# Rescheduling the MLP stages and the interaction copies within a step across the tensor, vector and scalar engines

A Trainium2 kernel in raw Bass, reviewed for correctness before it was run.

## The reference

~~~python
import numpy as np
import jax
import jax.numpy as jnp
def _softmax(x, axis=-1):
    return jax.nn.softmax(x, axis=axis)
def _gelu(x):
    return jax.nn.gelu(x, approximate=True)
def _silu(x):
    return jax.nn.silu(x)
def _sigmoid(x):
    return jax.nn.sigmoid(x)
def _layernorm(x, axis=-1, eps=1e-05):
    m = jnp.mean(x, axis=axis, keepdims=True)
    v = jnp.var(x, axis=axis, keepdims=True)
    return (x - m) / jnp.sqrt(v + eps)
def _scatter_add(tgt, idx, src, axis=0):
    return tgt.at[idx].add(src)
def _segment_sum(src, seg, n):
    return jax.ops.segment_sum(src, seg, n)
kernel_name = 'mk_dlrm_tower_d1_rec_r8_2fca9b'
def setup_inputs(seed: int=0):
    np.random.seed(seed)
    _w = jnp.asarray
    def _rec_inputs():
        import jax
        import jax.numpy as jnp
        _tk = jax.random.key(seed)
        dense_ctx = jax.random.normal(jax.random.fold_in(_tk, 190), (512, 16), jnp.float32)
        ids = jnp.stack([jax.random.randint(jax.random.fold_in(_tk, 200 + f), (512,), 0, v, jnp.int32) for f, v in enumerate([12500, 1000, 1000, 1250, 12500, 12500, 12500, 1000, 12500, 1000, 1250, 1250, 1000, 1250, 1000, 1000, 12500, 1250, 12500, 1250, 12500, 1250, 1250, 1000, 1000, 1250, 1250, 1250, 1250, 1250, 1000, 1000])], axis=1)
        tbl_0 = 0.05 * jax.random.normal(jax.random.fold_in(_tk, 500 + 0), (12500, 256), jnp.float32)
        tbl_1 = 0.05 * jax.random.normal(jax.random.fold_in(_tk, 500 + 1), (1000, 256), jnp.float32)
        tbl_2 = 0.05 * jax.random.normal(jax.random.fold_in(_tk, 500 + 2), (1000, 256), jnp.float32)
        tbl_3 = 0.05 * jax.random.normal(jax.random.fold_in(_tk, 500 + 3), (1250, 256), jnp.float32)
        tbl_4 = 0.05 * jax.random.normal(jax.random.fold_in(_tk, 500 + 4), (12500, 256), jnp.float32)
        tbl_5 = 0.05 * jax.random.normal(jax.random.fold_in(_tk, 500 + 5), (12500, 256), jnp.float32)
        tbl_6 = 0.05 * jax.random.normal(jax.random.fold_in(_tk, 500 + 6), (12500, 256), jnp.float32)
        tbl_7 = 0.05 * jax.random.normal(jax.random.fold_in(_tk, 500 + 7), (1000, 256), jnp.float32)
        tbl_8 = 0.05 * jax.random.normal(jax.random.fold_in(_tk, 500 + 8), (12500, 256), jnp.float32)
        tbl_9 = 0.05 * jax.random.normal(jax.random.fold_in(_tk, 500 + 9), (1000, 256), jnp.float32)
        tbl_10 = 0.05 * jax.random.normal(jax.random.fold_in(_tk, 500 + 10), (1250, 256), jnp.float32)
        tbl_11 = 0.05 * jax.random.normal(jax.random.fold_in(_tk, 500 + 11), (1250, 256), jnp.float32)
        tbl_12 = 0.05 * jax.random.normal(jax.random.fold_in(_tk, 500 + 12), (1000, 256), jnp.float32)
        tbl_13 = 0.05 * jax.random.normal(jax.random.fold_in(_tk, 500 + 13), (1250, 256), jnp.float32)
        tbl_14 = 0.05 * jax.random.normal(jax.random.fold_in(_tk, 500 + 14), (1000, 256), jnp.float32)
        tbl_15 = 0.05 * jax.random.normal(jax.random.fold_in(_tk, 500 + 15), (1000, 256), jnp.float32)
        tbl_16 = 0.05 * jax.random.normal(jax.random.fold_in(_tk, 500 + 16), (12500, 256), jnp.float32)
        tbl_17 = 0.05 * jax.random.normal(jax.random.fold_in(_tk, 500 + 17), (1250, 256), jnp.float32)
        tbl_18 = 0.05 * jax.random.normal(jax.random.fold_in(_tk, 500 + 18), (12500, 256), jnp.float32)
        tbl_19 = 0.05 * jax.random.normal(jax.random.fold_in(_tk, 500 + 19), (1250, 256), jnp.float32)
        tbl_20 = 0.05 * jax.random.normal(jax.random.fold_in(_tk, 500 + 20), (12500, 256), jnp.float32)
        tbl_21 = 0.05 * jax.random.normal(jax.random.fold_in(_tk, 500 + 21), (1250, 256), jnp.float32)
        tbl_22 = 0.05 * jax.random.normal(jax.random.fold_in(_tk, 500 + 22), (1250, 256), jnp.float32)
        tbl_23 = 0.05 * jax.random.normal(jax.random.fold_in(_tk, 500 + 23), (1000, 256), jnp.float32)
        tbl_24 = 0.05 * jax.random.normal(jax.random.fold_in(_tk, 500 + 24), (1000, 256), jnp.float32)
        tbl_25 = 0.05 * jax.random.normal(jax.random.fold_in(_tk, 500 + 25), (1250, 256), jnp.float32)
        tbl_26 = 0.05 * jax.random.normal(jax.random.fold_in(_tk, 500 + 26), (1250, 256), jnp.float32)
        tbl_27 = 0.05 * jax.random.normal(jax.random.fold_in(_tk, 500 + 27), (1250, 256), jnp.float32)
        tbl_28 = 0.05 * jax.random.normal(jax.random.fold_in(_tk, 500 + 28), (1250, 256), jnp.float32)
        tbl_29 = 0.05 * jax.random.normal(jax.random.fold_in(_tk, 500 + 29), (1250, 256), jnp.float32)
        tbl_30 = 0.05 * jax.random.normal(jax.random.fold_in(_tk, 500 + 30), (1000, 256), jnp.float32)
        tbl_31 = 0.05 * jax.random.normal(jax.random.fold_in(_tk, 500 + 31), (1000, 256), jnp.float32)
        _rk = jax.random.fold_in(_tk, 7)
        W_top1 = 0.0441942 * jax.random.normal(jax.random.fold_in(_tk, 801), (512, 512), jnp.float32)
        W_top2 = 0.0441942 * jax.random.normal(jax.random.fold_in(_tk, 802), (512, 256), jnp.float32)
        W_top3 = 0.0625 * jax.random.normal(jax.random.fold_in(_tk, 803), (256, 1), jnp.float32)
        b_top1 = jnp.zeros((512,), jnp.float32)
        b_top2 = jnp.zeros((256,), jnp.float32)
        return (dense_ctx, ids, tbl_0, tbl_1, tbl_2, tbl_3, tbl_4, tbl_5, tbl_6, tbl_7, tbl_8, tbl_9, tbl_10, tbl_11, tbl_12, tbl_13, tbl_14, tbl_15, tbl_16, tbl_17, tbl_18, tbl_19, tbl_20, tbl_21, tbl_22, tbl_23, tbl_24, tbl_25, tbl_26, tbl_27, tbl_28, tbl_29, tbl_30, tbl_31, W_top1, b_top1, W_top2, b_top2, W_top3)
    dense_ctx, ids, tbl_0, tbl_1, tbl_2, tbl_3, tbl_4, tbl_5, tbl_6, tbl_7, tbl_8, tbl_9, tbl_10, tbl_11, tbl_12, tbl_13, tbl_14, tbl_15, tbl_16, tbl_17, tbl_18, tbl_19, tbl_20, tbl_21, tbl_22, tbl_23, tbl_24, tbl_25, tbl_26, tbl_27, tbl_28, tbl_29, tbl_30, tbl_31, W_top1, b_top1, W_top2, b_top2, W_top3 = _rec_inputs()
    def _L0_rec_setup():
        import jax, jax.numpy as jnp
        import numpy as np
        B, N, D = (1024, 32, 256)
        key = jax.random.key(seed)
        x = jax.random.normal(key, (B, N, D), dtype=jnp.float32)
        return {'x': x}
    _L0_rec_all = _L0_rec_setup()
    _L0_rec_in = {k: v for k, v in _L0_rec_all.items() if k in ()}
    del _L0_rec_all
    return {'dense_ctx': dense_ctx, 'ids': ids, 'tbl_0': tbl_0, 'tbl_1': tbl_1, 'tbl_2': tbl_2, 'tbl_3': tbl_3, 'tbl_4': tbl_4, 'tbl_5': tbl_5, 'tbl_6': tbl_6, 'tbl_7': tbl_7, 'tbl_8': tbl_8, 'tbl_9': tbl_9, 'tbl_10': tbl_10, 'tbl_11': tbl_11, 'tbl_12': tbl_12, 'tbl_13': tbl_13, 'tbl_14': tbl_14, 'tbl_15': tbl_15, 'tbl_16': tbl_16, 'tbl_17': tbl_17, 'tbl_18': tbl_18, 'tbl_19': tbl_19, 'tbl_20': tbl_20, 'tbl_21': tbl_21, 'tbl_22': tbl_22, 'tbl_23': tbl_23, 'tbl_24': tbl_24, 'tbl_25': tbl_25, 'tbl_26': tbl_26, 'tbl_27': tbl_27, 'tbl_28': tbl_28, 'tbl_29': tbl_29, 'tbl_30': tbl_30, 'tbl_31': tbl_31, 'W_top1': W_top1, 'b_top1': b_top1, 'W_top2': W_top2, 'b_top2': b_top2, 'W_top3': W_top3}
def reference(dense_ctx, ids, tbl_0, tbl_1, tbl_2, tbl_3, tbl_4, tbl_5, tbl_6, tbl_7, tbl_8, tbl_9, tbl_10, tbl_11, tbl_12, tbl_13, tbl_14, tbl_15, tbl_16, tbl_17, tbl_18, tbl_19, tbl_20, tbl_21, tbl_22, tbl_23, tbl_24, tbl_25, tbl_26, tbl_27, tbl_28, tbl_29, tbl_30, tbl_31, W_top1, b_top1, W_top2, b_top2, W_top3):
    import jax
    import jax.numpy as jnp
    def _L0_rec_ref(x):
        import jax, jax.numpy as jnp
        import numpy as np
        B, N, D = (1024, 32, 256)
        b, n, d = x.shape
        iu, ju = jnp.triu_indices(n, k=1)
        dots = jnp.einsum('bnd,bmd->bnm', x, x)
        return dots[:, iu, ju]
    e = jnp.stack([tbl_0[ids[:, 0]], tbl_1[ids[:, 1]], tbl_2[ids[:, 2]], tbl_3[ids[:, 3]], tbl_4[ids[:, 4]], tbl_5[ids[:, 5]], tbl_6[ids[:, 6]], tbl_7[ids[:, 7]], tbl_8[ids[:, 8]], tbl_9[ids[:, 9]], tbl_10[ids[:, 10]], tbl_11[ids[:, 11]], tbl_12[ids[:, 12]], tbl_13[ids[:, 13]], tbl_14[ids[:, 14]], tbl_15[ids[:, 15]], tbl_16[ids[:, 16]], tbl_17[ids[:, 17]], tbl_18[ids[:, 18]], tbl_19[ids[:, 19]], tbl_20[ids[:, 20]], tbl_21[ids[:, 21]], tbl_22[ids[:, 22]], tbl_23[ids[:, 23]], tbl_24[ids[:, 24]], tbl_25[ids[:, 25]], tbl_26[ids[:, 26]], tbl_27[ids[:, 27]], tbl_28[ids[:, 28]], tbl_29[ids[:, 29]], tbl_30[ids[:, 30]], tbl_31[ids[:, 31]]], axis=1)
    z = _L0_rec_ref(e)
    z = z.reshape(z.shape[0], -1)
    h = jnp.concatenate([z, dense_ctx], axis=1)
    h = jnp.maximum(h @ W_top1 + b_top1, 0.0)
    h = jnp.maximum(h @ W_top2 + b_top2, 0.0)
    y = h @ W_top3
    return y
_drawn_inputs = setup_inputs
def setup_inputs(seed=0):
    import zlib
    import numpy as np
    out = dict(_drawn_inputs(seed))
    spreads = {'b_top1': (0.0, 0.1), 'b_top2': (0.0, 0.1)}
    factors = {}
    for name, (base, spread) in spreads.items():
        noise = np.random.default_rng([zlib.crc32(name.encode()), seed]).standard_normal(out[name].shape)
        drawn = base * np.exp(spread * noise) if base else spread * noise
        out[name] = jnp.asarray(drawn.astype(out[name].dtype))
    for name, factor in factors.items():
        out[name] = (out[name] * factor).astype(out[name].dtype)
    return out
~~~

## The kernel before

This version passed the check below.

~~~python
from contextlib import ExitStack
import concourse.bass as bass
from concourse import mybir
F32 = mybir.dt.float32
I32 = mybir.dt.int32
ALU = mybir.AluOpType
ACT = mybir.ActivationFunctionType
P = 128
FIELDS = 32
QUADS = P // FIELDS
BATCH = 512
DIM = 256
CHUNKS = DIM // P
GROUPS = BATCH // QUADS
STEP = 16
PAIRS = STEP // 2
HALF = STEP // 2
STEPS = GROUPS // STEP
BLOCK_STEPS = 2
BLOCK = BLOCK_STEPS * STEP * QUADS
BLOCKS = BATCH // BLOCK
SLOTS = FIELDS // QUADS
H1 = 512
H2 = 256
N1 = H1 // P
N2 = H2 // P
DENSE = 16
def tower_kernel(nc, ids, tables, dense, w1, w2, vectors, y):
    with ExitStack() as ctx:
        def sb(name, shape, dt=F32):
            return ctx.enter_context(nc.sbuf_tensor(name, shape, dt))
        def psum(name, shape):
            return ctx.enter_context(nc.psum_tensor(name, shape, F32))
        def sem(name):
            return ctx.enter_context(nc.semaphore(name))
        ids_sb = sb("ids_sb", [P, GROUPS + 1], I32)
        idx = sb("idx", [P, GROUPS], I32)
        ident = sb("ident", [P, P])
        rows = sb("rows", [P, STEP, DIM])
        xt = sb("xt", [P, 2, 2, DIM])
        z = sb("z", [P, SLOTS, BATCH])
        w1_sb = sb("w1_sb", [P, SLOTS, H1])
        w2_sb = sb("w2_sb", [P, N1, H2])
        vec_sb = sb("vec_sb", [P, N1 + 2 * N2])
        h1 = sb("h1", [P, N1, BLOCK])
        h2 = sb("h2", [P, N2, BLOCK])
        y_row = sb("y_row", [1, BATCH])
        b1 = vec_sb[:, 0:N1]
        b2 = vec_sb[:, N1:N1 + N2]
        w3 = vec_sb[:, N1 + N2:N1 + 2 * N2]
        xt_ps = psum("xt_ps", [P, 2, 2, DIM])
        gram_ps = psum("gram_ps", [P, 2, HALF, P])
        act_ps = psum("act_ps", [P, 4, BLOCK])
        dve_ps = psum("dve_ps", [P, 2, BLOCK])
        h1_ps = [act_ps[:, 0, :], act_ps[:, 1, :], act_ps[:, 2, :], dve_ps[:, 0, :]]
        h2_ps = [act_ps[:, 3, :], dve_ps[:, 1, :]]
        y_ps = act_ps[0:1, 0, :]
        ids_loaded = sem("ids_loaded")
        dense_loaded = sem("dense_loaded")
        w1_loaded = sem("w1_loaded")
        w2_loaded = sem("w2_loaded")
        vec_loaded = sem("vec_loaded")
        idx_ready = sem("idx_ready")
        ident_zeroed = sem("ident_zeroed")
        ident_ready = sem("ident_ready")
        rows_landed = [sem(f"rows_landed_{n}") for n in range(STEP)]
        transposed = sem("transposed")
        xt_dve = sem("xt_dve")
        xt_act = sem("xt_act")
        gram_done = sem("gram_done")
        z_dve = sem("z_dve")
        z_act = sem("z_act")
        h1_done = sem("h1_done")
        h1_act = sem("h1_act")
        h1_dve = sem("h1_dve")
        h2_done = sem("h2_done")
        h2_act = sem("h2_act")
        h2_dve = sem("h2_dve")
        y_done = sem("y_done")
        y_free = sem("y_free")
        y_stored = sem("y_stored")
        z_by_quad = z[:].rearrange("p s (g q) -> p q g s", q=QUADS)
        def copy_dots(copy, quads, first, slot0, count):
            half, at = slot0 // HALF, slot0 % HALF
            for q in quads:
                for jq in range(QUADS):
                    lo = 1 if jq == 0 else 0
                    j0 = FIELDS * q + SLOTS * jq
                    last = copy(
                        z_by_quad[FIELDS * jq:FIELDS * (jq + 1), q, bass.ds(first, count), lo:SLOTS],
                        gram_ps[FIELDS * q:FIELDS * (q + 1), half, at:at + count, j0 + lo:j0 + SLOTS])
            return last
        block = ctx.enter_context(nc.Block())
        @block.sync
        def _(sp):
            sp.dma_start(ids_sb[:], ids).then_inc(ids_loaded, 16)
            sp.wait_ge(transposed, 2)
            sp.dma_start(z[0:FIELDS, 0, :], dense).then_inc(dense_loaded, 16)
            for n in range(SLOTS):
                sp.wait_ge(transposed, n + 3)
                sp.dma_start(w1_sb[:, n, :], w1[:, n, :]).then_inc(w1_loaded, 16)
            sp.wait_ge(transposed, SLOTS + 3)
            sp.dma_start(w2_sb[:], w2.rearrange("(k p) n -> p k n", p=P)).then_inc(w2_loaded, 16)
            sp.wait_ge(y_free, 1 + BLOCKS)
            sp.dma_start(y.rearrange("b o -> o b"), y_row[:]).then_inc(y_stored, 16)
            sp.wait_ge(y_stored, 16)
        @block.gpsimd
        def _(pool):
            nc.gpsimd.memset(ident[:], 0.0).then_inc(ident_zeroed, 1)
            pool.wait_ge(ident_zeroed, 1)
            nc.gpsimd.affine_select(out=ident[:], in_=ident[:], compare_op=ALU.not_equal, fill=1.0,
                                    base=0, pattern=[[-1, P]], channel_multiplier=1).then_inc(ident_ready, 1)
            pool.wait_ge(idx_ready, 1)
            for g in range(GROUPS):
                if g >= STEP:
                    pool.wait_ge(transposed, g - STEP + 1)
                pool.indirect_dma_start(rows[:, g % STEP, :], None, tables,
                                        bass.IndirectOffsetOnAxis(idx[:, g:g + 1], 0)
                                        ).then_inc(rows_landed[g % STEP], 16)
        @block.tensor
        def _(pe):
            def transpose_group(s, n, bank, place):
                pe.wait_ge(rows_landed[n], 16 * (s + 1))
                for k in range(CHUNKS):
                    last = nc.tensor.transpose(xt_ps[:, bank, place, P * k:P * (k + 1)],
                                               rows[:, n, P * k:P * (k + 1)], ident[:])
                last.then_inc(transposed, 1)
            def gram_group(n, bank, place):
                for k in range(CHUNKS):
                    x = xt[:, bank, place, P * k:P * (k + 1)]
                    last = nc.tensor.matmul(gram_ps[:, n // HALF, n % HALF, :], x, x,
                                            start=(k == 0), stop=(k == CHUNKS - 1))
                return last
            def transpose_pair(s, p):
                for place in range(2):
                    transpose_group(s, 2 * p + place, p % 2, place)
            def gram_pair(s, p):
                if p % (HALF // 2) == 0:
                    pe.wait_ge(z_dve, 2 * s + 2 * p // HALF + 1)
                    pe.wait_ge(z_act, 2 * s + 2 * p // HALF + 1)
                pe.wait_ge(xt_act if p % 2 else xt_dve, PAIRS // 2 * s + p // 2 + 1)
                gram_group(2 * p, p % 2, 0)
                gram_group(2 * p + 1, p % 2, 1).then_inc(gram_done, 1)
            def step(s, mlp=None, last=False):
                for p in range(1, PAIRS - last):
                    transpose_pair(s, p)
                    gram_pair(s, p - 1)
                    if mlp and p in mlp:
                        mlp[p]()
                if not last:
                    transpose_pair(s + 1, 0)
                    gram_pair(s, PAIRS - 1)
                    return
                transpose_group(s, STEP - 2, 1, 0)
                gram_pair(s, PAIRS - 2)
                transpose_group(s, STEP - 1, 0, 0)
                pe.wait_ge(xt_act, PAIRS // 2 * (s + 1))
                gram_group(STEP - 2, 1, 0)
                pe.wait_ge(xt_dve, PAIRS // 2 * (s + 1) + 1)
                gram_group(STEP - 1, 0, 0).then_inc(gram_done, 1)
            def h1_part(col, features):
                for m in features:
                    for s in range(SLOTS):
                        last = nc.tensor.matmul(h1_ps[m], w1_sb[:, s, P * m:P * (m + 1)],
                                                z[:, s, bass.ds(col, BLOCK)],
                                                start=(s == 0), stop=(s == SLOTS - 1))
                last.then_inc(h1_done, 1)
            def h2_all(b):
                for m in range(N2):
                    for k in range(N1):
                        if m == 0 and k in (0, N1 - 1):
                            pe.wait_ge(h1_dve if k else h1_act, b + 1)
                        last = nc.tensor.matmul(h2_ps[m], w2_sb[:, k, P * m:P * (m + 1)],
                                                h1[:, k, :], start=(k == 0), stop=(k == N1 - 1))
                    last.then_inc(h2_done, 1)
            def y_all(b):
                for m in range(N2):
                    pe.wait_ge(h2_dve if m else h2_act, b + 1)
                    last = nc.tensor.matmul(y_ps[:, :], w3[:, m:m + 1], h2[:, m, :],
                                            start=(m == 0), stop=(m == N2 - 1))
                last.then_inc(y_done, 1)
            def mlp_stages(b, col, halves):
                def first():
                    pe.wait_ge(z_dve, 2 + halves)
                    pe.wait_ge(z_act, 2 + halves)
                    pe.wait_ge(y_free, b + 1)
                    h1_part(col, range(N1 - 1))
                return {2: first, 3: lambda: h1_part(col, [N1 - 1]),
                        5: lambda: h2_all(b), 7: lambda: y_all(b)}
            pe.wait_ge(ident_ready, 1)
            transpose_pair(0, 0)
            step(0)
            pe.wait_ge(dense_loaded, 16)
            pe.wait_ge(w1_loaded, 16 * SLOTS)
            pe.wait_ge(w2_loaded, 16)
            pe.wait_ge(vec_loaded, 16)
            with pe.Fori(0, BLOCKS - 1) as b:
                step(BLOCK_STEPS * b + 1)
                step(BLOCK_STEPS * b + 2, mlp_stages(b, BLOCK * b, 2 * BLOCK_STEPS * (b + 1)))
            step(STEPS - 1, last=True)
            for _, stage in sorted(mlp_stages(BLOCKS - 1, BATCH - BLOCK, 2 * STEPS).items()):
                stage()
        @block.vector
        def _(dve):
            dve.wait_ge(ids_loaded, 16)
            nc.vector.tensor_tensor(idx[:], ids_sb[:, 0:GROUPS],
                                    ids_sb[:, GROUPS:GROUPS + 1].to_broadcast([P, GROUPS]),
                                    ALU.add).then_inc(idx_ready, 1)
            dve.sem_inc(z_dve, 2)
            dve.sem_inc(y_free, 1)
            def copy_pair(s, p):
                dve.wait_ge(transposed, STEP * s + 2 * p + 2)
                nc.vector.tensor_copy(xt[:, 0], xt_ps[:, 0]).then_inc(xt_dve, 1)
            def dots(s, slot0, count):
                dve.wait_ge(gram_done, PAIRS * s + (slot0 + count) // 2)
                return copy_dots(nc.vector.tensor_copy, (0, 1), STEP * s + slot0, slot0, count)
            def step(s, mlp=None, first=False, last=False):
                for p in range(0, PAIRS, 2):
                    copy_pair(s, p)
                    if p == 0 and not first:
                        dots(s - 1, HALF, HALF).then_inc(z_dve, 1)
                    if mlp and p in mlp:
                        mlp[p]()
                    if p == PAIRS // 2:
                        dots(s, 0, HALF).then_inc(z_dve, 1)
                if last:
                    dots(s, HALF, HALF // 2)
                    dve.wait_ge(transposed, STEP * (s + 1))
                    nc.vector.tensor_copy(xt[:, 0, 0], xt_ps[:, 0, 0]).then_inc(xt_dve, 1)
                    dots(s, HALF + HALF // 2, HALF // 2).then_inc(z_dve, 1)
            def h1_relu(b):
                m = N1 - 1
                dve.wait_ge(h1_done, 2 * b + 2)
                nc.vector.tensor_scalar(h1[:, m, :], h1_ps[m], b1[:, m:m + 1], 0.0,
                                        ALU.add, ALU.max).then_inc(h1_dve, 1)
            def h2_relu(b):
                dve.wait_ge(h2_done, 2 * b + 2)
                nc.vector.tensor_scalar(h2[:, 1, :], h2_ps[1], b2[:, 1:2], 0.0,
                                        ALU.add, ALU.max).then_inc(h2_dve, 1)
            def y_copy(b):
                dve.wait_ge(y_done, b + 1)
                nc.vector.tensor_copy(y_row[:, bass.ts(b, BLOCK)], y_ps).then_inc(y_free, 1)
            def mlp_stages(b):
                def tail():
                    h2_relu(b)
                    y_copy(b)
                return {4: lambda: h1_relu(b), 6: tail}
            step(0, first=True)
            dve.wait_ge(vec_loaded, 16)
            with dve.Fori(0, BLOCKS - 1) as b:
                step(BLOCK_STEPS * b + 1)
                step(BLOCK_STEPS * b + 2, mlp_stages(b))
            step(STEPS - 1, last=True)
            for _, stage in sorted(mlp_stages(BLOCKS - 1).items()):
                stage()
        @block.scalar
        def _(act):
            act.dma_start(vec_sb[:], vectors).then_inc(vec_loaded, 16)
            act.sem_inc(z_act, 2)
            def copy_pair(s, p):
                act.wait_ge(transposed, STEP * s + 2 * p + 2)
                nc.scalar.copy(xt[:, 1], xt_ps[:, 1]).then_inc(xt_act, 1)
            def dots(s, slot0, count):
                act.wait_ge(gram_done, PAIRS * s + (slot0 + count) // 2)
                return copy_dots(nc.scalar.copy, (2, 3), STEP * s + slot0, slot0, count)
            def step(s, mlp=None, first=False, last=False):
                for p in range(1, PAIRS - last, 2):
                    copy_pair(s, p)
                    if p == 1 and not first:
                        dots(s - 1, HALF, HALF).then_inc(z_act, 1)
                    if mlp and p in mlp:
                        mlp[p]()
                    if p == PAIRS // 2 - 1:
                        dots(s, 0, HALF).then_inc(z_act, 1)
                if last:
                    dots(s, HALF, HALF // 2)
                    act.wait_ge(transposed, STEP * (s + 1) - 1)
                    nc.scalar.copy(xt[:, 1, 0], xt_ps[:, 1, 0]).then_inc(xt_act, 1)
                    dots(s, HALF + HALF // 2, HALF // 2).then_inc(z_act, 1)
            def h1_relu(b):
                act.wait_ge(h1_done, 2 * b + 1)
                for m in range(N1 - 1):
                    last = nc.scalar.activation(h1[:, m, :], h1_ps[m], ACT.Relu,
                                                bias=b1[:, m:m + 1])
                last.then_inc(h1_act, 1)
            def h2_relu(b):
                act.wait_ge(h2_done, 2 * b + 1)
                nc.scalar.activation(h2[:, 0, :], h2_ps[0], ACT.Relu,
                                     bias=b2[:, 0:1]).then_inc(h2_act, 1)
            def mlp_stages(b):
                return {3: lambda: h1_relu(b), 5: lambda: h2_relu(b)}
            step(0, first=True)
            act.wait_ge(vec_loaded, 16)
            with act.Fori(0, BLOCKS - 1) as b:
                step(BLOCK_STEPS * b + 1)
                step(BLOCK_STEPS * b + 2, mlp_stages(b))
            step(STEPS - 1, last=True)
            for _, stage in sorted(mlp_stages(BLOCKS - 1).items()):
                stage()
def interaction_weights(w_top1):
    import numpy as np
    out = np.zeros((QUADS, FIELDS, SLOTS, w_top1.shape[1]), w_top1.dtype)
    i, j = np.triu_indices(FIELDS, k=1)
    out[j // SLOTS, i, j % SLOTS] = w_top1[:len(i)]
    out[0, :DENSE, 0] = w_top1[len(i):]
    return out.reshape(P, SLOTS, -1)
def kernel(**inputs):
    import numpy as np
    import concourse.bacc as bacc
    from concourse.bass_utils import run_bass_kernel_spmd
    a = {name: np.asarray(x) for name, x in inputs.items()}
    tables = [a[f"tbl_{f}"] for f in range(FIELDS)]
    starts = np.cumsum([0] + [len(t) for t in tables[:-1]]).astype(np.int32)
    ids = a["ids"].reshape(GROUPS, QUADS, FIELDS).transpose(1, 2, 0).reshape(P, GROUPS)
    dense = np.zeros((FIELDS, BATCH), a["dense_ctx"].dtype)
    dense[:DENSE] = a["dense_ctx"].T
    arrays = {
        "ids": np.concatenate([ids, np.tile(starts, QUADS).reshape(P, 1)], axis=1),
        "tables": np.concatenate(tables, axis=0),
        "dense": dense,
        "w1": interaction_weights(a["W_top1"]),
        "w2": np.ascontiguousarray(a["W_top2"]),
        "vectors": np.ascontiguousarray(np.concatenate(
            [a[n].reshape(-1, P) for n in ("b_top1", "b_top2", "W_top3")], axis=0).T),
    }
    nc = bacc.Bacc("TRN2", target_bir_lowering=False, num_devices=1)
    args = [nc.dram_tensor(name, x.shape, mybir.dt.from_np(x.dtype), kind="ExternalInput").ap()
            for name, x in arrays.items()]
    y = nc.dram_tensor("y", (BATCH, 1), F32, kind="ExternalOutput").ap()
    tower_kernel(nc, *args, y)
    run = run_bass_kernel_spmd(nc, [arrays], core_ids=[0])
    return run.results[0]["y"]
~~~

## The change

The step boundary is moved so that each step ends with its own second half of dot products copied out, instead of carrying that copy into the following step. The vector engine copies the first transposed pair of the next step ahead of that work, so the tensor engine is fed across the boundary. With the interactions complete earlier, the MLP of the previous block starts at pair 1, and its stages are respaced over the tensor, scalar and vector engines. The `first` flags disappear, because the heads no longer read step s-1, and the vector engine's prologue is now one `copy_pair(0, 0)`.

~~~diff
--- before.py
+++ after.py
@@ -184,10 +184,10 @@
                     pe.wait_ge(z_dve, 2 + halves)
                     pe.wait_ge(z_act, 2 + halves)
                     pe.wait_ge(y_free, b + 1)
                     h1_part(col, range(N1 - 1))
-                return {2: first, 3: lambda: h1_part(col, [N1 - 1]),
-                        5: lambda: h2_all(b), 7: lambda: y_all(b)}
+                return {1: first, 2: lambda: h1_part(col, [N1 - 1]),
+                        4: lambda: h2_all(b), 5: lambda: y_all(b)}
             pe.wait_ge(ident_ready, 1)
             transpose_pair(0, 0)
             step(0)
             pe.wait_ge(dense_loaded, 16)
@@ -213,22 +213,23 @@
                 nc.vector.tensor_copy(xt[:, 0], xt_ps[:, 0]).then_inc(xt_dve, 1)
             def dots(s, slot0, count):
                 dve.wait_ge(gram_done, PAIRS * s + (slot0 + count) // 2)
                 return copy_dots(nc.vector.tensor_copy, (0, 1), STEP * s + slot0, slot0, count)
-            def step(s, mlp=None, first=False, last=False):
-                for p in range(0, PAIRS, 2):
+            def step(s, mlp=None, last=False):
+                for p in range(2, PAIRS, 2):
                     copy_pair(s, p)
-                    if p == 0 and not first:
-                        dots(s - 1, HALF, HALF).then_inc(z_dve, 1)
-                    if mlp and p in mlp:
+                    if mlp:
                         mlp[p]()
                     if p == PAIRS // 2:
                         dots(s, 0, HALF).then_inc(z_dve, 1)
-                if last:
-                    dots(s, HALF, HALF // 2)
-                    dve.wait_ge(transposed, STEP * (s + 1))
-                    nc.vector.tensor_copy(xt[:, 0, 0], xt_ps[:, 0, 0]).then_inc(xt_dve, 1)
-                    dots(s, HALF + HALF // 2, HALF // 2).then_inc(z_dve, 1)
+                if not last:
+                    copy_pair(s + 1, 0)
+                    dots(s, HALF, HALF).then_inc(z_dve, 1)
+                    return
+                dots(s, HALF, HALF // 2)
+                dve.wait_ge(transposed, STEP * (s + 1))
+                nc.vector.tensor_copy(xt[:, 0, 0], xt_ps[:, 0, 0]).then_inc(xt_dve, 1)
+                dots(s, HALF + HALF // 2, HALF // 2).then_inc(z_dve, 1)
             def h1_relu(b):
                 m = N1 - 1
                 dve.wait_ge(h1_done, 2 * b + 2)
                 nc.vector.tensor_scalar(h1[:, m, :], h1_ps[m], b1[:, m:m + 1], 0.0,
@@ -240,13 +241,11 @@
             def y_copy(b):
                 dve.wait_ge(y_done, b + 1)
                 nc.vector.tensor_copy(y_row[:, bass.ts(b, BLOCK)], y_ps).then_inc(y_free, 1)
             def mlp_stages(b):
-                def tail():
-                    h2_relu(b)
-                    y_copy(b)
-                return {4: lambda: h1_relu(b), 6: tail}
-            step(0, first=True)
+                return {2: lambda: h1_relu(b), 4: lambda: h2_relu(b), 6: lambda: y_copy(b)}
+            copy_pair(0, 0)
+            step(0)
             dve.wait_ge(vec_loaded, 16)
             with dve.Fori(0, BLOCKS - 1) as b:
                 step(BLOCK_STEPS * b + 1)
                 step(BLOCK_STEPS * b + 2, mlp_stages(b))
@@ -262,22 +261,22 @@
                 nc.scalar.copy(xt[:, 1], xt_ps[:, 1]).then_inc(xt_act, 1)
             def dots(s, slot0, count):
                 act.wait_ge(gram_done, PAIRS * s + (slot0 + count) // 2)
                 return copy_dots(nc.scalar.copy, (2, 3), STEP * s + slot0, slot0, count)
-            def step(s, mlp=None, first=False, last=False):
+            def step(s, mlp=None, last=False):
                 for p in range(1, PAIRS - last, 2):
                     copy_pair(s, p)
-                    if p == 1 and not first:
-                        dots(s - 1, HALF, HALF).then_inc(z_act, 1)
+                    if p == PAIRS // 2 - 1:
+                        dots(s, 0, HALF).then_inc(z_act, 1)
                     if mlp and p in mlp:
                         mlp[p]()
-                    if p == PAIRS // 2 - 1:
-                        dots(s, 0, HALF).then_inc(z_act, 1)
-                if last:
-                    dots(s, HALF, HALF // 2)
-                    act.wait_ge(transposed, STEP * (s + 1) - 1)
-                    nc.scalar.copy(xt[:, 1, 0], xt_ps[:, 1, 0]).then_inc(xt_act, 1)
-                    dots(s, HALF + HALF // 2, HALF // 2).then_inc(z_act, 1)
+                if not last:
+                    dots(s, HALF, HALF).then_inc(z_act, 1)
+                    return
+                dots(s, HALF, HALF // 2)
+                act.wait_ge(transposed, STEP * (s + 1) - 1)
+                nc.scalar.copy(xt[:, 1, 0], xt_ps[:, 1, 0]).then_inc(xt_act, 1)
+                dots(s, HALF + HALF // 2, HALF // 2).then_inc(z_act, 1)
             def h1_relu(b):
                 act.wait_ge(h1_done, 2 * b + 1)
                 for m in range(N1 - 1):
                     last = nc.scalar.activation(h1[:, m, :], h1_ps[m], ACT.Relu,
@@ -287,10 +286,10 @@
                 act.wait_ge(h2_done, 2 * b + 1)
                 nc.scalar.activation(h2[:, 0, :], h2_ps[0], ACT.Relu,
                                      bias=b2[:, 0:1]).then_inc(h2_act, 1)
             def mlp_stages(b):
-                return {3: lambda: h1_relu(b), 5: lambda: h2_relu(b)}
-            step(0, first=True)
+                return {1: lambda: h1_relu(b), 3: lambda: h2_relu(b)}
+            step(0)
             act.wait_ge(vec_loaded, 16)
             with act.Fori(0, BLOCKS - 1) as b:
                 step(BLOCK_STEPS * b + 1)
                 step(BLOCK_STEPS * b + 2, mlp_stages(b))
~~~

## The check

The check is the build for the chip, then a run in the instruction-level simulator with its race detector on. The run must end, and the outputs must be finite and agree with the reference within bounds. The ways it can end:

A. it passes
B. a data race: two accesses to the same memory (SBUF, PSUM or DRAM) that nothing orders, a PSUM bank conflict among them
C. a semaphore race: a wait that different increments can meet, or an increment or clear that is not ordered with a wait and can change what the wait sees
D. deadlock or hang: instructions wait on each other for ever, whether the build finds the cycle, the simulator stops, or the run times out
E. NaN or inf turns up in an output or on the way
F. wrong values: finite, but they differ from the reference by more than the check allows
G. a read of memory that was never written or still holds another tile's data, or an access out of bounds
H. the build refuses the kernel: no space, an operand or instruction that the hardware rules do not allow, or a check of the builder such as low-precision accumulation
I. the chip stops the program with an error

## The review, before the run

The change only moves work inside each engine's stream. The risks are therefore a wait whose producer now sits behind a consumer, a shifted count, and an ordering that used to come free from the old position.

**Counts.**
- `xt_dve`: the prologue gives 1, pairs 2, 4 and 6 of step 0 give 2 to 4, and `copy_pair(s + 1, 0)` gives 5. PE asks for `PAIRS // 2 * s + p // 2 + 1`, which is 5 at s=1, p=0. Step 7 brings it to 32, and the single-group copy makes 33, the value PE waits for.
- `xt_act`: four per step, 31 after pair 5 of step 7, then 32 from the half copy.
- `z_dve` and `z_act`: both start at 2. Step s leaves 2s+3 after half 0 and 2s+4 after half 1. PE needs 2s+1 and 2s+2 before it overwrites the halves in step s, which match the previous step's copies. `first` needs 2+4(b+1), which is 6 for b=0, reached at the end of step 1. The final block needs 18, and 2+16 is 18.
- `gram_done`: 8 per step. The last step waits for 62 and then 64, and PE produces both.

**Deadlock, traced through step s=2b+2.** This is the place that deserves the least trust.
- PE p=1: `gram_pair(s,0)` needs the early `copy_pair(s,0)`. `first` needs half 1 of step s-1, which both engines copy at the end of that step on `gram_done` 8s, already signalled. `y_free` b+1 comes from the previous block's `y_copy`, or for b=0 from `dve.sem_inc(y_free, 1)`.
- ACT p=1 raises `xt_act` before `h1_relu`, so PE reaches stage 2 freely.
- DVE p=2 raises `xt_dve` and then waits for `h1_done` 2b+2. PE reaches that through `gram_pair(s,1)`, which needs only ACT's pair 1.
- ACT p=3 now runs `dots(s, 0, HALF)` before `h2_relu`. It needs `gram_done` 8s+4, which is `gram_pair(s,3)` at PE p=4, issued before `h2_all`. That gram needs `xt_act` 4s+2, raised just before the dots. No cycle.
- DVE p=4 raises pair 4's copy, then waits for `h2_done` 2b+2, which depends on `h1_act` and `h1_dve` from earlier stages.
- PE p=5 needs pair 4's copy and z counts from step s-1, then `h2_act` and `h2_dve`. DVE p=6 then gets `y_done`.
- At the step end, DVE waits for transposes of `(s+1,0)`, which PE issues after `gram_pair(s,6)`, fed by DVE's pair 6. `gram_pair(s,7)` needs ACT's pair 7, copied before ACT's final dots.

**Buffer reuse.**
- `xt_ps`: before transposing pair p, PE has waited in gram p-2 for that bank's copy.
- `xt`: the copy of pair p waits for transposes issued after gram p-2 in PE order. This also holds across the step boundary.
- `z`: `h1_part` reads only block b's columns, after both z waits. Step s writes the next block's columns, and only after `gram_done` 8s+4, which follows both h1 stages on PE.
- `h1` and `h2`: the next writer waits for a PE increment issued after the old reads.

**PSUM banks.**
- `xt_ps` takes two banks, `gram_ps` four, `act_ps` one; `dve_ps` fills half of one. DVE and ACT share gram banks only in different quadrants, as before.
- `act_ps`: h2 waits for `h1_act`, y waits for `h2_act`, and the next h1 waits for `y_free`. `dve_ps` is ordered by `h1_dve` and `h2_dve`. The Trainium skill's PSUM page says two engines on one bank and quadrant collide; each such pair here has a semaphore between them.
- Accumulation groups within a bank are sequential, so a start flag never cuts an open sum.

**Remaining checks.**
- DVE's unconditional `mlp[p]()` is called with 2, 4 and 6, exactly its keys. PE keys 1, 2, 4, 5 and ACT keys 1, 3 lie in their ranges.
- No call still passes `first=True`. The sorted epilogue keeps h1, h2, y order on each engine.
- Weights and biases are still awaited before the loop. Host layout, shapes and arithmetic are unchanged.

Chances: A 93%, B 2%, C 1%, D 2%, E 0.3%, F 0.7%, G 0.3%, H 0.5%, I 0.2%.

Forecast: A

## The result

The version passed the check.

## Which parts matter

Each of these was run through the same check:

- the change without its part at lines 217 to 222 (from `def step(s, mlp=None, first=False, last=False):`) of the kernel before: was refused by the build ("IndexError: For AP AP { tensor: Py(0x7f2d8907fba0), offset: Int(0), ap: BoxedI64Pairs([[4096, 128], [1, 4], [4, 128], [512, 8]]), const_val: None, runtime_checks: RuntimeChecks(None), dep_tracking_offset: None }, index DynSlice for dimension 2 may be out of range: dim.start bounded by [Some(-8), -8] may be negative. This range may be overly conservative - you can refine it with nc.s_assert_within/ge/le() /   line 249, in _: step(0) /   line 221, in step: dots(s - 1, HALF, HALF).then_inc(z_dve, 1)")
- the change without its part at lines 226 to 230 (from `if last:`) of the kernel before: deadlocked ("DeadlockException: Deadlock detected! / simulate(): machine quiescent with 42 timeline(s) still parked — deadlock: /   core 0 I-1201: parked on SemWait { wait: SyncWait { sync_type: semaphore, id: 124, ant_name: Some("transposed"), wait_mode: sem_ge_reg, wait_value: None, wait_reg: Some("DVE_tmp_1198") }, receive_overhead_ns: 7 }")
- the change without its part at lines 266 to 279 (from `def step(s, mlp=None, first=False, last=False):`) of the kernel before: was refused by the build ("IndexError: For AP AP { tensor: Py(0x7ff7075cbba0), offset: Int(0), ap: BoxedI64Pairs([[4096, 128], [1, 4], [4, 128], [512, 8]]), const_val: None, runtime_checks: RuntimeChecks(None), dep_tracking_offset: None }, index DynSlice for dimension 2 may be out of range: dim.start bounded by [Some(-8), -8] may be negative. This range may be overly conservative - you can refine it with nc.s_assert_within/ge/le() /   line 291, in _: step(0) /   line 269, in step: dots(s - 1, HALF, HALF).then_inc(z_act, 1)")

## Why

It holds because every moved piece of work still follows what it consumes, and none of it stands behind a wait that depends on it.

**The step boundary on the vector engine.** `copy_pair(s + 1, 0)` now follows the pair loop in each step that is not the last, just before the second-half dots, and the loop starts at pair 2.
- PE asks in `gram_pair(s, 0)` for `xt_dve` of `PAIRS // 2 * s + p // 2 + 1`, which is 5 at s=1. The prologue copy gives 1, pairs 2, 4 and 6 of step 0 bring 4, and the boundary copy brings 5.
- With the old tail at lines 226 to 230 kept, that fifth increment vanishes (as do the second-half dots and their `z_dve` increment), and the run deadlocked. Counting the first loop trip (b=0, s=1): PE runs `transpose_pair(s, 1)`, leaving `transposed` at 16+2+2 = 20, then waits in `gram_pair(s, 0)` for `xt_dve` 5 while it stands at 4. The vector engine goes from step 0 straight to `copy_pair(s, 2)` and waits for `transposed` 22, which PE would raise only after that gram. The tool text shows a vector-engine wait on `transposed`. PE's side is counted from the code.

**The early copy into `xt`.** PE issues `transpose_pair(s + 1, 0)` after `gram_pair(s, PAIRS - 2)`, the last reader of bank 0 of `xt`. Waiting for those transposes therefore also waits for that reader.

**The heads and their callers.** `step(0)` no longer passes `first=True`. With the old head on the vector or the scalar engine, `dots(s - 1, HALF, HALF)` runs at s=0 with start 16·(−1)+8 = −8. Both builds refused exactly that index.

**The gram banks.** PE overwrites half 0 in step s after 2s+1 on `z_dve` and `z_act`, and half 1 after 2s+2. Both start at 2 and gain two per step, so these are the copies of the same half of step s−1. Moving the second half's copy to the step's end keeps the count.

**The stage tables.** In step s=2b+2, `y_all` sits at PE stage 5 and waits for `h2_act` and `h2_dve`.
- The vector engine runs `h2_relu` at p=4, after a copy that needs only pair 4's transposes, which PE issues before `h2_all`.
- Had `h2_relu` stayed at p=6, the vector engine would first wait in `copy_pair(s, 6)` for `transposed` 16s+14. PE would stand in stage 5 at 16s+12, waiting for `h2_dve`. That is a deadlock by count (not run).
- The scalar engine runs `dots(s, 0, HALF)` before `h2_relu` at p=3. It needs `gram_done` 8s+4, which `gram_pair(s, 3)` raises at PE p=4, before `h2_all`.

**MLP start and banks.** `first` waits for `2 + halves`, that is 4b+6, which step 2b+1 reaches at its end, so block b's columns of `z` are complete. In `act_ps`, h2 waits for `h1_act`, y for `h2_act`, and the next block for `y_free`. In `dve_ps`, the second h2 group follows the `h1_dve` wait, and the next h1 follows the `h2_dve` wait in `y_all`.

**Not settled.** The three runs test only the step functions of the vector and scalar engines. Neither PE's new table alone nor the scalar reordering at p=3 alone was run. No run shows whether the schedule is faster.

## On a chip

The vector and scalar engines may read the same gram bank at once, the first on partitions 0-63 and the second on 64-127. The PSUM page of the Trainium skill reports different quadrants of one bank as measured clean on trn2, so this rests on that page and on the partition slices in `copy_dots`. No run of this kernel on a chip is shown.

## The review in hindsight

The forecast was right. The deciding step was the trace through one MLP step in engine order. It showed that the vector and scalar engines each raise their `xt` increment before they wait on an MLP stage, and that PE's stage 5 meets `h2_dve` from the vector engine's p=4.

The `xt_dve` count was equally sound: "and `copy_pair(s + 1, 0)` gives 5" names the very increment whose absence deadlocked the run with the old vector tail. The remark that no call still passes `first=True` was checked only as a leftover argument. The left-out runs show the other side: with an old head kept, the missing argument sends index −8 to the build. That is no fault in the review, since the new heads no longer read step s−1.

## What to carry to other kernels

When work moves across a loop boundary, recount every semaphore at the first trip. Dropping the vector engine's new tail, and with it the copy at the boundary, left `xt_dve` one short by count, and the kernel deadlocked. Change prologue, head, tail and call sites together: an old head under a new call reached back to step −1 and was refused by the build. For stages spread over several engines, write down what each engine waits for before its stage, and check that the producer can reach it without itself waiting on that stage or on anything behind it.
